# A change to a kernel

A Trainium2 kernel in raw Bass. Each change is traced through the code before it is run; then its result is given, and at the end why.

## The inputs

From the reference program:

~~~python
kernel_name = 'mk_cond_resid_d4_seqx_r2_4a7519'
~~~

The reference program's inputs, by name, type and shape:

~~~text
x: float32 [16, 512, 512]
cond_1024: float32 [16, 512]
itok_BxS_2_50255: int32 [16, 512]
L0_cond_conv_b: float32 [512]
L0_cond_Wp: float32 [512, 128]
L0_cond_bp: float32 [128]
L0_cond_Ws: float32 [512, 64]
L0_cond_bs: float32 [64]
L0_cond_A_log: float32 [64]
L0_cond_dt_log: float32 [64]
L0_cond_Wo: float32 [64, 512]
L0_cond_bo: float32 [512]
L1_cond_Wx: float32 [512, 2048]
L1_cond_Wh: float32 [512, 2048]
L1_cond_b: float32 [2048]
L2_cond_time_maa_k: float32 [512]
L2_cond_time_maa_r: float32 [512]
L2_cond_w_recept: float32 [512, 512]
L2_cond_w_key: float32 [16, 512, 1024]
L2_cond_w_value: float32 [16, 1024, 512]
~~~

## The kernel

This version passes the check below. Parts that the changes do not touch are left out, as marked.

~~~python
from contextlib import ExitStack
import concourse.bass as bass
from concourse import mybir
F32 = mybir.dt.float32
I32 = mybir.dt.int32
F32R = mybir.dt.float32r
ALU = mybir.AluOpType
ACT = mybir.ActivationFunctionType
AX = mybir.AxisListType
P = 128
B, T, D = 16, 512, 512
KD = D // P
H = 512
N_STATE = 64
TAPS = 16
NTOK = B * T
STEPS = 8
TILE = STEPS * B
NTILE = T // STEPS
HALO = (TAPS - 1) * B
WIN = HALO + TILE
E = 16
FF = 1024
KF = FF // P
CAP = max(4, NTOK // E)
GCOLS = 4 * P
MIX = 512
# ... lines 28 to 33 stand in the diff
        self.nc, self.top, self.last, self.made = nc, 0, 0, 0
        self.base = -(-nc.sbuf_base // 32) * 32
        ctx.enter_context(nc.sbuf_tensor("slab", [P, self.SLAB // 4], F32))
    def __call__(self, *shape, dt=F32, at=None):
# ... lines 38 to 40 left out
        self.last = self.top if at is None else at
        if at is None:
            self.top += -(-size // 32) * 32
        assert self.top <= self.SLAB, self.top
        self.made += 1
        return self.nc.alloc_sbuf_tensor_at(f"buf{self.made}", [P, *shape], dt, offset=self.base + self.last)[:]
def build(nc, ins, out):
    x2_d = nc.dram_tensor("x2_scratch", (KD, P, NTOK), F32, kind="Internal").ap()
    xw_d = nc.dram_tensor("input_gates_scratch", (2, KD, TILE, GCOLS), F32, kind="Internal").ap()
    r_d = nc.dram_tensor("gate_scratch", (KD, P, NTOK), F32, kind="Internal").ap()
    slot_d = nc.dram_tensor("slot_scratch", (NTOK,), I32, kind="Internal").ap()
    rows_d = nc.dram_tensor("expert_in_scratch", (E * CAP, D), F32, kind="Internal").ap()
    y_d = nc.dram_tensor("expert_out_scratch", (E * CAP + 1, D), F32, kind="Internal").ap()
    with ExitStack() as ctx:
        carve = Carver(nc, ctx)
        banks = [ctx.enter_context(nc.psum_tensor(f"bank{i}", [P, 512], F32)) for i in range(8)]
        ident = carve(P)
        cond = carve(KD, B)
# ... lines 59 to 77 stand in the diff
    expert_no = carve(E, SEG)
    slot_base = carve(E, SEG)
    onehot = carve(E, SEG)
    segment = carve(E, SEG)
    count = carve(E, SEG)
    before = carve(P)
    offset = carve(E)
    slot_f = carve(SEG)
    slot_i = carve(SEG).bitcast(I32)
    psum_off = banks[0]
# ... lines 88 to 107 stand in the diff
            src = slot_d.rearrange("(b c t) -> t b c", b=B, t=STEPS)
# ... lines 109 to 119 stand in the diff
            nc.gpsimd.iota(expert_no, pattern=[[1, E], [0, SEG]], base=0, channel_multiplier=0,
                           allow_small_or_imprecise_dtypes=True).then_inc(consts, 1)
            nc.gpsimd.iota(slot_base, pattern=[[CAP, E], [0, SEG]], base=-1 - E * CAP, channel_multiplier=0,
                           allow_small_or_imprecise_dtypes=True).then_inc(consts, 1)
            pool.wait_ge(consts, 5)
            nc.gpsimd.affine_select(out=ident, in_=ident, compare_op=ALU.not_equal, fill=1.0, base=0,
                                    pattern=[[-1, P]], channel_multiplier=1).then_inc(consts, 1)
            nc.gpsimd.affine_select(out=before, in_=before, compare_op=ALU.is_ge, fill=1.0, base=0,
                                    pattern=[[-1, P]], channel_multiplier=1).then_inc(consts, 1)
            nc.gpsimd.memset(segment[:, :, 0:1], 0.0).then_inc(consts, 1)
        @block.tensor
        def _(pe):
            pe.wait_ge(consts, 8)
            pe.wait_ge(steps, 6)
            nc.tensor.matmul(psum_off[:, 0:E], before, count[:, :, SEG - 1], start=True,
                             stop=True).then_inc(offsets_made, 1)
        @block.vector
        def _(dve):
            v = nc.vector
            dve.wait_ge(ids_landed, 16)
            v.tensor_scalar(hashed, ids, E - 1, None, ALU.bitwise_and).then_inc(steps, 1)
            dve.wait_ge(steps, 1)
            v.tensor_scalar(ids, hashed, float(HASH), None, ALU.mult).then_inc(steps, 1)
            dve.wait_ge(steps, 2)
            v.tensor_scalar(hashed, ids, E - 1, None, ALU.bitwise_and).then_inc(steps, 1)
            dve.wait_ge(steps, 3)
            v.tensor_copy(expert, hashed).then_inc(steps, 1)
            dve.wait_ge(steps, 4)
            dve.wait_ge(consts, 8)
            v.tensor_tensor(onehot, expert.unsqueeze(1).broadcast_to([P, E, SEG]), expert_no,
                            ALU.is_equal).then_inc(steps, 1)
            dve.wait_ge(steps, 5)
            v.tensor_tensor_scan(count.rearrange("p e i -> p (e i)"), segment.rearrange("p e i -> p (e i)"),
                                 onehot.rearrange("p e i -> p (e i)"), 0.0, ALU.mult, ALU.add).then_inc(steps, 1)
            dve.wait_ge(offsets_made, 1)
            v.tensor_copy(offset, psum_off[:, 0:E]).then_inc(steps, 1)
            dve.wait_ge(steps, 7)
            v.tensor_tensor(count, count, offset.unsqueeze(2).broadcast_to([P, E, SEG]),
                            ALU.add).then_inc(steps, 1)
            dve.wait_ge(steps, 8)
            v.scalar_tensor_tensor(out=onehot, in0=count, scalar=float(CAP), in1=onehot, op0=ALU.is_le,
                                   op1=ALU.mult).then_inc(steps, 1)
            v.tensor_tensor(count, count, slot_base, ALU.add).then_inc(steps, 1)
            dve.wait_ge(steps, 10)
            v.tensor_tensor(count, count, onehot, ALU.mult).then_inc(steps, 1)
            dve.wait_ge(steps, 11)
# ... lines 166 to 179 stand in the diff
    center = [carve(KD, TILE) for _ in range(2)]
    conv = [carve(KD, TILE) for _ in range(2)]
# ... lines 182 to 192 stand in the diff
    pre_ifg, pre_o = carve(3 * P), carve(P)
    sig_if, sig_o = carve(2, P), carve(P)
    gcand, cell, term_f, term_i, tanh_cT = [carve(P) for _ in range(5)]
    c_gate, z_abs, z_exp, z_ln, z_relu, drive_b = [carve(TILE)[0:N_STATE] for _ in range(6)]
    y = carve(TILE)[0:N_STATE + 1]
    drive = carve(B, STEPS)[0:N_STATE]
    state = carve(B, STEPS)[0:N_STATE]
# ... lines 200 to 206 stand in the diff
             "pre_g_ready", "pre_o_ready", "if_ready", "g_ready", "o_ready", "terms_ready", "c_ready",
             "tc_ready", "xw_summed", "xw_ready", "soft_abs", "sp_passed", "pool_passed"]
    s = {n: ctx.enter_context(nc.semaphore("rc_" + n)) for n in names}
    window_landed, center_landed, laid_landed, x2_stored, xw_stored = (
        [ctx.enter_context(nc.semaphore(f"rc_{n}{i}")) for i in range(2)]
# ... lines 212 to 222 stand in the diff
    PROJECT_AT, INPUTS_AT, SOFT_AT, SCAN_AT, OUTPUTS_AT = 0, 1, 0, 6, 7
    def tiles(eng, body):
        for n in range(2):
            body(n, 0, n, 3)
# ... lines 227 to 233 left out
    with nc.Block() as block:
        @block.sync
        def _(sp):
# ... lines 237 to 241 left out
            def load_window(m, par):
                if later(m, 2):
                    sp.wait_ge(s["conv_done"], KD * TAPS * (m - 1))
                sp.dma_start(window[par], x_dram[:, :, bass.ds(m * TILE - HALO, WIN)])\
                    .then_inc(window_landed[par], 16)
            def lay_out(m, par):
                def out(q):
                    sp.wait_ge(s["xw_ready"], KD * m + q + 1)
                    sp.dma_start(xw_d[par, q], xw[:, q, :]).then_inc(xw_stored[q % 2], 16)
                def back(q):
                    sp.wait_ge(xw_stored[q % 2], 32 * m + 16 * (q // 2) + 16)
                    sp.dma_start(laid[par][32 * q:32 * q + B, :, :],
                                 xw_d[par, q].rearrange("(t b) n -> b t n", b=B)).then_inc(laid_landed[par], 16)
                out(0)
                for q in range(1, KD):
                    out(q)
# ... lines 258 to 273 stand in the diff
            load_center(2, 0)
            def tile(n, pair, par, ahead):
                if ahead == 3:
                    load_center(n + 3, 1 - par)
# ... lines 278 to 281 left out
                sp.dma_start(x2_d.rearrange("c p n -> p c n")[:, :, bass.ds(n * TILE, TILE)], x2[par])\
# ... lines 283 to 288 left out
        @block.gpsimd
        def _(pool):
            g = nc.gpsimd
            g.memset(window[0][:, :, 0:HALO], 0.0).then_inc(s["bufs_zeroed"], 1)
            g.memset(window[1][:, :, 0:HALO - TILE], 0.0).then_inc(s["bufs_zeroed"], 1)
            g.memset(cell, 0.0).then_inc(s["bufs_zeroed"], 1)
            g.memset(state, 0.0).then_inc(s["bufs_zeroed"], 1)
            for par in range(2):
                g.memset(laid[par], 0.0).then_inc(s["bufs_zeroed"], 1)
# ... lines 298 to 305 stand in the diff
            def split_low(n, par):
                pool.wait_ge(s["x1_hi_ready"], n + 1)
                if later(n, 2):
# ... lines 309 to 314 stand in the diff
                if later(n, 2):
                    pool.wait_ge(x2_stored[par], 16 * pair)
                for st in range(STEPS):
                    pool.wait_ge(s["hT_ready"], STEPS * n + st + 2)
                    cols = slice(st * B, (st + 1) * B)
                    g.tensor_tensor(x2[par][:, :, cols], x1[par][:, :, cols], hT[(st + 1) % 2][:, :, 0:B], ALU.add)\
                        .then_inc(s["hT_free"], 1)
# ... lines 322 to 327 stand in the diff
            def project(n, par):
                pe.wait_ge(s["conv_done"], KD * TAPS * (n + 1))
                if later(n, 1):
                    pe.wait_ge(s["drive_ready"], n)
                for k in range(KD):
                    last = mm(proj_ps, wp[:, k, :], conv[par][:, k, :], start=k == 0, stop=k == KD - 1)
                last.then_inc(s["proj_done"], 1)
            def inputs(n, par):
                pe.wait_ge(center_landed[par], 16 * (n // 2 + 1) if isinstance(n, int) else 8 * (n - par) + 16)
                pe.wait_ge(s["soft_abs"], n + 1)
                for k in range(KD):
                    last = mm(u_ps, ws[:, k, :], center[par][:, k, :], start=k == 0,
                              stop=k == KD - 1)
                last.then_inc(s["u_done"], 1)
            def outputs(n, par):
                pe.wait_ge(s["y_ready"], n + 1)
                for m in range(KD):
                    last = mm(out_ps[:, m * P:(m + 1) * P], wo[:, m * P:(m + 1) * P], y, start=True, stop=True)
                last.then_inc(s["out_done"], 1)
            def input_products(n, par, start, count):
                for i in range(start, start + count):
                    q, k, part = i // (KD * 3), i // 3 % KD, i % 3
                    cols = slice(q * GCOLS, (q + 1) * GCOLS)
                    if i == 0:
                        pe.wait_ge(s["x1_split"], n + 1)
                    if k == 0 and part == 0 and (later(n, 1) or q >= 2):
                        pe.wait_ge(s["xw_ready"], KD * n + q - 1)
                    last = mm(xw_ps[q % 2][:, :], (x1_lo if part == 2 else x1_hi)[par][:, k, :],
                              (wx_lo if part == 1 else wx_hi)[:, k, cols], start=k == 0 and part == 0,
# ... lines 357 to 371 stand in the diff
                    pe.wait_ge(s["hT_ready"], STEPS * n + st + 1)
                    for bank, c0, c1, done_sem in ((ifg_ps, 0, 3 * P, "ifg_done"), (o_gate_ps, 3 * P, 4 * P, "o_done")):
                        for k in range(KD):
                            for j in range(KD):
                                last = mm(bank[32 * j:32 * j + 32, 0:c1 - c0], hT[st % 2][:, k, :],
                                          wh[:, k, j * GCOLS + c0:j * GCOLS + c1], start=k == 0, stop=k == KD - 1,
                                          skip_group_check=True)
                        last.then_inc(s[done_sem], 1)
# ... lines 380 to 382 left out
                    input_products(n + 1, 1 - par, done, first)
                    pe.wait_ge(s["c_ready"], STEPS * n + st + 1)
                    nc.tensor.transpose(cell_turned[:, 0:P], cell, ident).then_inc(s["c_turned"], 1)
                    input_products(n + 1, 1 - par, done + first, second)
                    pe.wait_ge(s["o_ready"], STEPS * n + st + 1)
                    nc.tensor.transpose(o_turned[:, 0:P], sig_o, ident).then_inc(s["o_turned"], 1)
                    input_products(n + 1, 1 - par, done + first + second, share - first - second)
# ... lines 390 to 397 left out
        @block.scalar
        def _(act):
            a = nc.scalar.activation
            def soft_first(n):
# ... lines 402 to 404 left out
                a(c_gate, proj_ps[N_STATE:2 * N_STATE, :], ACT.Tanh, bias=bp_c).then_inc(s["gate_c_ready"], 1)
                a(z_relu, proj_ps[0:N_STATE, :], ACT.Relu, bias=bp_b)
                a(z_abs, proj_ps[0:N_STATE, :], ACT.Abs, bias=bp_b).then_inc(s["soft_abs"], 1)
# ... lines 408 to 411 left out
                a(z_ln, z_exp, ACT.Ln, bias=1.0).then_inc(s["soft_ready"], 1)
            def split_high(n, par):
                act.wait_ge(s["x1_ready"], n + 1)
# ... lines 415 to 421 stand in the diff
            for i in range(2):
                a(scratch[:, i:i + 1], scratch[:, i:i + 1], ACT.Exp, scale=-1.0).then_inc(s["soft_exp"], 1)
# ... lines 424 to 430 stand in the diff
                soft_first(n)
                soft_last(n)
                split_high(n, n)
# ... lines 434 to 452 left out
        @block.vector
        def _(dve):
            v = nc.vector
            def convolve(n, pair, par, lots):
                if 0 in lots:
                    dve.wait_ge(window_landed[par], 16 * (pair + 1))
                    if later(n, 2):
                        dve.wait_ge(s["proj_done"], n - 1)
                for i in lots:
                    for k in range(KD):
                        src = window[par][:, k, i * B:i * B + TILE]
                        if i == 0:
                            v.tensor_scalar(conv[par][:, k, :], src, taps[:, k, 0:1], conv_b[:, k:k + 1], ALU.mult,
                                            ALU.add).then_inc(s["conv_done"], 1)
                        else:
                            dve.wait_ge(s["conv_done"], KD * TAPS * n + KD * (i - 1) + k + 1)
                            v.scalar_tensor_tensor(out=conv[par][:, k, :], in0=src, scalar=taps[:, k, i:i + 1],
                                                   in1=conv[par][:, k, :], op0=ALU.mult,
                                                   op1=ALU.add).then_inc(s["conv_done"], 1)
            def scan(n):
# ... lines 473 to 476 left out
                v.scalar_tensor_tensor(out=drive.rearrange("p b t -> p t b"),
                                       in0=u_ps.rearrange("p (t b) -> p t b", b=B),
                                       scalar=bs, in1=drive_b.rearrange("p (t b) -> p t b", b=B), op0=ALU.add,
                                       op1=ALU.mult).then_inc(s["drive_ready"], 1)
                dve.wait_ge(s["drive_ready"], n + 1)
                v.scalar_tensor_tensor(out=drive[:, :, 0], in0=state[:, :, STEPS - 1], scalar=decay,
# ... lines 483 to 489 left out
                v.scalar_tensor_tensor(out=y[0:N_STATE].rearrange("p (t b) -> p t b", b=B),
                                       in0=state.rearrange("p b t -> p t b"), scalar=delta,
# ... lines 492 to 497 left out
                v.tensor_tensor(x1[par].rearrange("p k n -> p (k n)"), out_ps[:, :],
                                center[par].rearrange("p k n -> p (k n)"), ALU.add).then_inc(s["x1_ready"], 1)
            def keep_inputs(n, q):
# ... lines 501 to 507 stand in the diff
            v.scalar_tensor_tensor(out=scratch[:, 2:3], in0=a_log, scalar=0.0, in1=scratch[:, 1:2], op0=ALU.max,
                                   op1=ALU.add).then_inc(s["small_ready"], 1)
            dve.wait_ge(s["small_ready"], 6)
            v.tensor_tensor(scratch[:, 3:4], delta, scratch[:, 2:3], ALU.mult).then_inc(s["small_ready"], 1)
            dve.wait_ge(s["small_ready"], 7)
            v.tensor_scalar(decay, scratch[:, 3:4], -1.0, 1.0, ALU.mult, ALU.add).then_inc(s["small_ready"], 1)
            dve.wait_ge(s["small_ready"], 8)
            nc.vector.memset(y[N_STATE:], 1.0).then_inc(s["y_ones"], 1)
            dve.wait_ge(s["bufs_zeroed"], 8)
            flat = decays.rearrange("p b t -> p (b t)")
            v.tensor_scalar(flat, flat, decay, None, ALU.mult).then_inc(s["small_ready"], 1)
            dve.wait_ge(s["small_ready"], 9)
            convolve(0, 0, 0, range(TAPS))
            for k in range(KD):
                dve.wait_ge(s["wx_hi_ready"], k + 1)
                v.tensor_tensor(wx_lo[:, k, :], wx_raw[:, k, :], wx_hi[:, k, :].bitcast(F32), ALU.subtract)\
# ... lines 524 to 534 stand in the diff
                for st in range(STEPS):
                    t1 = STEPS * n + st + 1
                    dve.wait_ge(s["ifg_done"], t1)
                    v.tensor_tensor(pre_ifg[:, 0:2 * P], ifg_ps[:, 0:2 * P], laid[par][:, st, 0:2 * P], ALU.add)\
# ... lines 539 to 555 left out
                    if ahead >= 1 and st in KEEP_AT:
                        keep_inputs(n + 1, KEEP_AT[st])
# ... lines 558 to 561 left out
                    if ahead >= 3:
                        convolve(n + 3, pair + 1 + par, 1 - par, (2 * st, 2 * st + 1))
            tiles(dve, tile)
def mix_phase(nc, ctx, ins, carve, banks, keep, x2_d, r_d, rows_d):
    ident, cond, slot = keep["ident"], keep["cond"], keep["slot"]
    wr = carve(KD, D)
# ... lines 568 to 573 left out
    rows = [carve(SUB, D) for _ in range(2)]
    index = [[carve(1).bitcast(I32) for _ in range(SUB)] for _ in range(2)]
    r_ps, t_ps = banks[0:4], banks[4:8]
    names = ["weights_landed", "halo_ready", "shift_ready", "xk_ready", "xr_ready", "r_summed", "gate_ready",
             "rows_turned", "rows_ready", "index_ready", "passed"]
    s = {n: ctx.enter_context(nc.semaphore("mx_" + n)) for n in names}
    landed, gate_stored, scattered = ([ctx.enter_context(nc.semaphore(f"mx_{n}{i}")) for i in range(2)]
# ... lines 581 to 587 left out
    x2v, rv = x2_d.rearrange("c p n -> p c n"), r_d.rearrange("c p n -> p c n")
    with nc.Block() as block:
        @block.sync
        def _(sp):
            sp.dma_start(wr, ins["wr"]).then_inc(s["weights_landed"], 16)
            sp.dma_start(maa_k, ins["maa_k"]).then_inc(s["weights_landed"], 16)
            sp.dma_start(maa_r, ins["maa_r"]).then_inc(s["weights_landed"], 16)
            def tile(n, pair, par, first):
                if not first:
                    sp.wait_ge(s["xr_ready"], KD * (n - 1))
                if first and par == 0:
                    sp.dma_start(win[0][:, :, B:], x2v[:, :, 0:MIX]).then_inc(landed[0], 16)
                else:
                    sp.dma_start(win[par], x2v[:, :, bass.ds(n * MIX - B, B + MIX)]).then_inc(landed[par], 16)
            tiles(sp, tile)
            for par in range(2):
                sp.wait_ge(landed[par], 16 * NMIX // 2)
        @block.gpsimd
        def _(pool):
            nc.gpsimd.tensor_copy(win[0][:, :, 0:B], cond).then_inc(s["halo_ready"], 1)
            def tile(n, pair, par, first):
                if not first:
                    pool.wait_ge(scattered[par], 16 * SUB * pair)
                    pool.sem_inc(s["passed"], 1)
                for u in range(SUB):
                    nc.gpsimd.tensor_copy(index[par][u], slot[:, bass.ds(n * SUB + u, 1)])\
                        .then_inc(s["index_ready"], 1)
                pool.wait_ge(s["index_ready"], SUB * n + SUB)
                for u in range(SUB):
                    pool.wait_ge(s["rows_ready"], SUB * n + u + 1)
                    pool.sem_inc(s["passed"], 1)
                    nc.gpsimd.indirect_dma_start(
                        out=rows_d, out_offset=bass.IndirectOffsetOnAxis(ap=index[par][u], axis=0),
                        in_=rows[par][:, u, :], in_offset=None, bounds_check=E * CAP - 1,
                        oob_is_err=False).then_inc(scattered[par], 16)
            tiles(pool, tile)
            for par in range(2):
                pool.wait_ge(scattered[par], 16 * SUB * (NMIX // 2))
        @block.tensor
        def _(pe):
            pe.wait_ge(s["weights_landed"], 48)
            def tile(n, pair, par, first):
                for u in range(SUB):
# ... lines 631 to 633 left out
                    for k in range(KD):
                        last = nc.tensor.transpose(t_ps[u][:, k * P:(k + 1) * P], xk[par][:, k, u * P:(u + 1) * P],
                                                   ident)
                    last.then_inc(s["rows_turned"], 1)
                pe.wait_ge(s["xr_ready"], KD * (n + 1))
                for m in range(KD):
                    if not (first and par == 0):
                        pe.wait_ge(s["gate_ready"], KD * n + m - KD + 1)
                    for k in range(KD):
                        last = nc.tensor.matmul(r_ps[m][:, :], wr[:, k, m * P:(m + 1) * P], xr[par][:, k, :],
                                                start=k == 0, stop=k == KD - 1)
                    last.then_inc(s["r_summed"], 1)
            tiles(pe, tile)
        @block.scalar
        def _(act):
            def tile(n, pair, par, first):
                if not first:
                    act.wait_ge(scattered[par], 16 * SUB * pair)
                for u in range(SUB):
                    act.wait_ge(s["rows_turned"], SUB * n + u + 1)
                    nc.scalar.activation(rows[par][:, u, :], t_ps[u][:, :], ACT.Copy).then_inc(s["rows_ready"], 1)
                if not first:
                    act.wait_ge(gate_stored[par], 16 * pair)
                for m in range(KD):
                    act.wait_ge(s["r_summed"], KD * n + m + 1)
                    nc.scalar.activation(gate[par][:, m, :], r_ps[m][:, :], ACT.Sigmoid).then_inc(s["gate_ready"], 1)
                act.wait_ge(s["gate_ready"], KD * n + KD)
                act.dma_start(rv[:, :, bass.ds(n * MIX, MIX)], gate[par]).then_inc(gate_stored[par], 16)
            tiles(act, tile)
            for par in range(2):
                act.wait_ge(gate_stored[par], 16 * NMIX // 2)
        @block.vector
        def _(dve):
            v = nc.vector
            dve.wait_ge(s["weights_landed"], 48)
            dve.wait_ge(s["halo_ready"], 1)
            def tile(n, pair, par, first):
                dve.wait_ge(landed[par], 16 * (pair + 1))
                v.tensor_tensor(shift[par], win[par][:, :, 0:MIX], win[par][:, :, B:], ALU.subtract)\
                    .then_inc(s["shift_ready"], 1)
                dve.wait_ge(s["shift_ready"], n + 1)
                for dst, maa, done, used, per in ((xk, maa_k, "xk_ready", "rows_turned", SUB),
                                                  (xr, maa_r, "xr_ready", "r_summed", KD)):
                    if not first:
                        dve.wait_ge(s[used], per * (n - 1))
                    for k in range(KD):
                        v.scalar_tensor_tensor(out=dst[par][:, k, :], in0=shift[par][:, k, :],
                                               scalar=maa[:, k:k + 1], in1=win[par][:, k, B:], op0=ALU.mult,
                                               op1=ALU.add).then_inc(s[done], 1)
            tiles(dve, tile)
def split_products(nc, out, left, right, first, last):
    nc.tensor.matmul(out, left[0], right[0], start=first, stop=False)
    nc.tensor.matmul(out, left[0], right[1], start=False, stop=False)
    return nc.tensor.matmul(out, left[1], right[0], start=False, stop=last)
def expert_phase(nc, ctx, ins, carve, banks, keep, rows_d, y_d):
    ident = keep["ident"]
    NS = CAP // P
    wk_raw, wv_raw = carve(KD, FF), carve(KF, D)
    wk_hi, wk_lo = carve(KD, FF, dt=F32R), carve(KD, FF, dt=F32R)
    wv_hi, wv_lo = carve(KF, D, dt=F32R), carve(KF, D, dt=F32R)
    rows = [carve(NS, D) for _ in range(2)]
    xT_hi, xT_lo = ([carve(KD, CAP, dt=F32R) for _ in range(2)] for _ in range(2))
    relu = [carve(CAP) for _ in range(2)]
    square = [carve(CAP) for _ in range(2)]
    hid_hi, hid_lo = carve(KF, CAP, dt=F32R), carve(KF, CAP, dt=F32R)
    y = [carve(D) for _ in range(2)]
    t_ps, h_ps, y_ps = banks[0:2], banks[2:6], banks[6:8]
# ... lines 701 to 703 left out
    s = {n: ctx.enter_context(nc.semaphore("ex_" + n)) for n in names}
    landed, stored = ([ctx.enter_context(nc.semaphore(f"ex_{n}{i}")) for i in range(2)]
                      for n in ("rows_landed", "y_stored"))
    def experts(eng, body):
        for e in range(2):
            body(e, e)
        with eng.Fori(1, E // 2 - 1) as pair:
            for par in range(2):
                body(2 * pair + par, par)
        for e in range(E - 2, E):
# ... lines 714 to 716 left out
    def is_last(e):
        return isinstance(e, int) and e == E - 1
    with nc.Block() as block:
        @block.sync
        def _(sp):
            def load_rows(e, par):
                if later(e, 2):
                    sp.wait_ge(s["turned"], KD * (e - 1))
                src = rows_d[bass.ds(e * CAP, CAP), :].rearrange("(a p) d -> p a d", p=P)
                sp.dma_start(rows[par], src).then_inc(landed[par], 16)
            load_rows(0, 0)
            def one(e, par):
                if later(e, 1):
                    sp.wait_ge(s["wk_ready"], KD * e)
                sp.dma_start(wk_raw, ins["wk"][:, bass.ds(e * KD, KD), :]).then_inc(s["wk_landed"], 16)
                if not is_last(e):
                    load_rows(e + 1, 1 - par)
                if later(e, 1):
                    sp.wait_ge(s["wv_ready"], KF * e)
                sp.dma_start(wv_raw, ins["wv"][:, bass.ds(e * KF, KF), :]).then_inc(s["wv_landed"], 16)
            experts(sp, one)
        @block.gpsimd
        def _(pool):
            def one(e, par):
                for a in range(NS):
                    pool.wait_ge(s["y_ready"], NS * e + a + 1)
                    pool.dma_start(y_d[bass.ds(e * CAP + a * P, P), :], y[a % 2]).then_inc(stored[a % 2], 16)
            experts(pool, one)
            for par in range(2):
                pool.wait_ge(stored[par], 16 * E * NS // 2)
        @block.tensor
        def _(pe):
            def turn(e, par):
                pe.wait_ge(landed[par], 16 * (e // 2 + 1) if isinstance(e, int) else 8 * (e - par) + 16)
                for k in range(KD):
                    if later(e, 1) or k >= 2:
                        pe.wait_ge(s["xT_ready"], KD * e + k - 1)
                    for a in range(NS):
                        last = nc.tensor.transpose(t_ps[k % 2][:, a * P:(a + 1) * P],
                                                   rows[par][:, a, k * P:(k + 1) * P], ident)
                    last.then_inc(s["turned"], 1)
            turn(0, 0)
            def one(e, par):
                pe.wait_ge(s["wk_ready"], KD * (e + 1))
                pe.wait_ge(s["xT_ready"], KD * (e + 1))
                for f in range(KF):
# ... lines 763 to 765 left out
                    for k in range(KD):
                        last = split_products(nc, h_ps[f % 4][:, :], (wk_hi[:, k, cols], wk_lo[:, k, cols]),
                                              (xT_hi[par][:, k, :], xT_lo[par][:, k, :]), k == 0, k == KD - 1)
                    last.then_inc(s["h_summed"], 1)
# ... lines 770 to 773 left out
                for a in range(NS):
# ... lines 775 to 777 left out
                    for f in range(KF):
                        last = split_products(nc, y_ps[a % 2][:, :], (hid_hi[:, f, cols], hid_lo[:, f, cols]),
                                              (wv_hi[:, f, :], wv_lo[:, f, :]), f == 0, f == KF - 1)
                    last.then_inc(s["y_summed"], 1)
            experts(pe, one)
        @block.scalar
# ... lines 784 to 815 left out
        @block.vector
# ... lines 817 to 848 left out
def mask_phase(nc, ctx, ins, carve, banks, keep, x2_d, r_d, y_d, out):
    ident, cond, slot = keep["ident"], keep["cond"], keep["slot"]
# ... lines 851 to 853 left out
    rows = [carve(D) for _ in range(4)]
# ... lines 855 to 865 left out
    t_ps = banks[0:2]
    names = ["index_ready", "passed", "turned", "gated_ready", "x3_ready", "places_made", "abs_ready", "inv_ready", "pi_ready",
             "half_ready", "rv_ready", "limit_ready", "cum_ready", "chosen_ready", "level_ready", "masked_ready", "final_ready"]
    s = {n: ctx.enter_context(nc.semaphore("mk_" + n)) for n in names}
    gathered = [ctx.enter_context(nc.semaphore(f"mk_gathered{i}")) for i in range(4)]
    landed, stored = ([ctx.enter_context(nc.semaphore(f"mk_{n}{i}")) for i in range(2)] for n in ("landed", "stored"))
# ... lines 872 to 879 left out
    def units(eng, body):
# ... lines 881 to 885 left out
        for par in range(2):
            body(NU - 2 + par, par, NU // 2 - 1, "last")
    x3_flat = x3.rearrange("p c b t -> p (c b t)")
    x2v, rv_d = x2_d.rearrange("c p n -> p c n"), r_d.rearrange("c p n -> p c n")
# ... lines 890 to 892 left out
    with nc.Block() as block:
        @block.sync
        def _(sp):
            def tile(n, quad, i, first):
                if not (first and i < 2):
                    sp.wait_ge(s["x3_ready"], n - 1)
                sp.dma_start(x2[i % 2], x2v[:, :, bass.ds(n * P, P)]).then_inc(landed[i % 2], 16)
                sp.dma_start(gate[i % 2], rv_d[:, :, bass.ds(n * P, P)]).then_inc(landed[i % 2], 16)
            tiles(sp, tile)
            def unit(u, par, pair, kind):
                sp.wait_ge(s["final_ready"], u + 1)
                sp.dma_start(out[:, bass.ds(u * T, T)], final[par]).then_inc(stored[par], 16)
            units(sp, unit)
            for par in range(2):
                sp.wait_ge(stored[par], 16 * NU // 2)
        @block.gpsimd
        def _(pool):
            g = nc.gpsimd
            g.iota(places, pattern=[[1, T + 1]], base=0, channel_multiplier=0,
# ... lines 912 to 915 left out
            def tile(n, quad, i, first):
# ... lines 917 to 922 left out
                g.indirect_dma_start(out=rows[i], out_offset=None, in_=y_d,
# ... lines 924 to 933 left out
        @block.tensor
        def _(pe):
            def tile(n, quad, i, first):
                pe.wait_ge(gathered[i], 16 * (quad + 1))
                if not (first and i < 2):
                    pe.wait_ge(s["gated_ready"], n - 1)
                for k in range(KD):
                    last = nc.tensor.transpose(t_ps[i % 2][:, k * P:(k + 1) * P], rows[i][:, k * P:(k + 1) * P], ident)
                last.then_inc(s["turned"], 1)
            tiles(pe, tile)
        @block.scalar
        def _(act):
            act.wait_ge(s["places_made"], 4)
            act.wait_ge(s["x3_ready"], NTILE)
            def absolute(u, par, kind):
                if kind != "first":
                    act.wait_ge(s["masked_ready"], u - 1)
                nc.scalar.activation(ax[par][:, 0:T], x3_of(u), ACT.Abs,
                                     accum_out=total[:, par:par + 1]).then_inc(s["abs_ready"], 1)
            def unit(u, par, pair, kind):
                if kind == "first" and par == 0:
                    absolute(0, 0, "first")
                act.wait_ge(s["inv_ready"], u + 1)
                if kind != "first":
                    act.wait_ge(s["masked_ready"], u - 1)
                nc.scalar.activation(pi[par], ax[par][:, 0:T], ACT.Exp, scale=inv[:, par:par + 1],
                                     accum_out=pi_sum[:, par:par + 1]).then_inc(s["pi_ready"], 1)
                if not (kind == "last" and par == 1):
                    absolute(u + 1, 1 - par, "first" if kind == "first" and par == 0 else "mid")
            units(act, unit)
        @block.vector
        def _(dve):
            v = nc.vector
            def tile(n, quad, i, first):
# ... lines 968 to 973 left out
                for k in range(KD):
                    dst = x3[:, k, :, bass.ds(n * STEPS, STEPS)].rearrange("p b t -> p t b")
                    last = v.tensor_tensor(dst, gated[par][:, k, :].rearrange("p (t b) -> p t b", b=B),
                                           x2[par][:, k, :].rearrange("p (t b) -> p t b", b=B), ALU.add)
                last.then_inc(s["x3_ready"], 1)
# ... lines 979 to 987 left out
            def unit(u, par, pair, kind):
# ... lines 989 to 997 left out
                if not (kind == "last" and par == 1):
# ... lines 999 to 1012 left out
def kernel(**inputs):
# ... lines 1014 to 1017 left out
    def gate_blocks(w):
        lead = w.shape[:-1]
        by_gate = w.reshape(lead + (4, KD, P))[..., (0, 1, 3, 2), :, :]
        return _np.swapaxes(by_gate, -3, -2).reshape(lead + (4 * H,))
    arrays = {
        "xT": a["x"].transpose(2, 1, 0).reshape(KD, P, NTOK),
        "ids": a["itok_BxS_2_50255"].reshape(P, NTOK // P),
        "condT": a["cond_1024"].T,
        "Wh": gate_blocks(a["L1_cond_Wh"]), "Wx": gate_blocks(a["L1_cond_Wx"]), "b": gate_blocks(a["L1_cond_b"]),
        "Wp": a["L0_cond_Wp"], "Ws": a["L0_cond_Ws"], "Wo": a["L0_cond_Wo"], "conv_b": a["L0_cond_conv_b"],
# ... lines 1028 to 1034 left out
    ins = {k: nc.dram_tensor("in_" + k, v.shape, mybir.dt.from_np(v.dtype), kind="ExternalInput").ap()
# ... lines 1036 to 1038 left out
        ins[k] = ins[k].rearrange("(k p) n -> p k n", p=P)
    ins["bo"] = ins["bo"].rearrange("(o n) -> o n", o=1)
    for k in ("conv_b", "maa_k", "maa_r"):
        ins[k] = ins[k].rearrange("(k p) -> p k", p=P)
    for k in ("bs", "A_log", "dt_log"):
        ins[k] = ins[k].rearrange("(p o) -> p o", o=1)
# ... lines 1045 to 1051 left out
~~~

## The check

Each version is built for the chip and then run in the instruction-level simulator with its race detector on. The run must end, and the outputs must be finite and agree with the reference within bounds. A version can fail by a data race, a semaphore race, a deadlock, NaN or inf, wrong values, a read of memory that it has not written, or a refusal by the build. The simulator fills memory that was never written with NaN and refuses most reads of bytes that still belong to an earlier tile.

## Change 1, to the kernel above

~~~diff
--- before.py
+++ after.py
@@ -28,6 +28,7 @@
 NMIX = NTOK // MIX
 SUB = MIX // P
 HASH = 5099 % E
+ZROWS = 4
 class Carver:
     SLAB = 212800
     def __init__(self, nc, ctx):
@@ -59,19 +60,37 @@
         slot = carve(NTILE).bitcast(I32)
         keep = dict(ident=ident, cond=cond, slot=slot)
         base = carve.top
-        route_phase(nc, ctx, ins, carve, banks, keep, slot_d, rows_d, y_d)
-        carve.top = base
-        recur_phase(nc, ctx, ins, carve, banks, keep, x2_d, xw_d)
+        early = early_weights(nc, ctx, ins, carve)
+        after_early = carve.top
+        route_phase(nc, ctx, ins, carve, banks, keep, early, slot_d)
+        carve.top = after_early
+        recur_phase(nc, ctx, ins, carve, banks, keep, early, x2_d, xw_d, rows_d, y_d)
         carve.top = base
         mix_phase(nc, ctx, ins, carve, banks, keep, x2_d, r_d, rows_d)
         carve.top = base
         expert_phase(nc, ctx, ins, carve, banks, keep, rows_d, y_d)
         carve.top = base
         mask_phase(nc, ctx, ins, carve, banks, keep, x2_d, r_d, y_d, out)
-def route_phase(nc, ctx, ins, carve, banks, keep, slot_d, rows_d, y_d):
+def early_weights(nc, ctx, ins, carve):
+    w = {"wh": carve(KD, 4 * H), "wx_lo": carve(KD, 4 * H, dt=F32R)}
+    w["wx_raw"] = carve(KD, 4 * H, at=carve.last)
+    w["xw_bias"] = carve(KD, GCOLS)
+    w["wp"], w["ws"] = carve(KD, 2 * N_STATE), carve(KD, N_STATE)
+    w["wo"] = carve(D)[0:N_STATE + 1]
+    w["conv_b"] = carve(KD)
+    for name in ("bp_b", "bp_c", "bs", "a_log", "dt_log"):
+        w[name] = carve(1)[0:N_STATE]
+    w["small_loads"] = [
+        (w["conv_b"], ins["conv_b"]), (w["wp"], ins["Wp"]), (w["ws"], ins["Ws"]), (w["wo"][0:N_STATE], ins["Wo"]),
+        (w["wo"][N_STATE:], ins["bo"]), (w["bp_b"], ins["bp"][0]), (w["bp_c"], ins["bp"][1]), (w["bs"], ins["bs"]),
+        (w["a_log"], ins["A_log"]), (w["dt_log"], ins["dt_log"]),
+        (w["xw_bias"], ins["b"].partition_broadcast(P).rearrange("p (k n) -> p k n", k=KD))]
+    for name in ("small_landed", "wx_landed", "wh_landed"):
+        w[name] = ctx.enter_context(nc.semaphore("early_" + name))
+    return w
+def route_phase(nc, ctx, ins, carve, banks, keep, early, slot_d):
     SEG = NTOK // P
     ident, cond, slot = keep["ident"], keep["cond"], keep["slot"]
-    zeros = carve(4 * D)
     ids = carve(SEG).bitcast(I32)
     hashed = carve(SEG).bitcast(I32)
     expert = carve(SEG)
@@ -88,20 +107,13 @@
     def sem(name):
         return ctx.enter_context(nc.semaphore(name))
     ids_landed, cond_landed = sem("rt_ids_landed"), sem("rt_cond_landed")
-    zeroed, consts, steps = sem("rt_zeroed"), sem("rt_consts"), sem("rt_vector_steps")
-    zero_stored, offsets_made = sem("rt_zero_stored"), sem("rt_offsets_made")
+    consts, steps, offsets_made = sem("rt_consts"), sem("rt_vector_steps"), sem("rt_offsets_made")
     slots_stored, slots_landed = sem("rt_slots_stored"), sem("rt_slots_landed")
-    NZERO = E * CAP // (4 * P)
     with nc.Block() as block:
         @block.sync
         def _(sp):
             sp.dma_start(ids, ins["ids"]).then_inc(ids_landed, 16)
             sp.dma_start(cond, ins["condT"]).then_inc(cond_landed, 16)
-            sp.wait_ge(zeroed, 1)
-            for z in range(NZERO):
-                sp.dma_start(rows_d[z * 4 * P:(z + 1) * 4 * P, :].rearrange("(p r) d -> p (r d)", r=4),
-                             zeros).then_inc(zero_stored, 16)
-            sp.dma_start(y_d[E * CAP:E * CAP + 1, :], zeros[0:1, 0:D]).then_inc(zero_stored, 16)
             sp.wait_ge(steps, 13)
             sp.dma_start(slot_d.rearrange("(p i) -> p i", p=P), slot_i).then_inc(slots_stored, 16)
             sp.wait_ge(slots_stored, 16)
@@ -109,11 +121,15 @@
             for t in range(STEPS):
                 sp.dma_start(slot[t * B:(t + 1) * B, :], src[t], allow_slow_non_contiguous=True).then_inc(slots_landed, 16)
             sp.wait_ge(slots_landed, 16 * STEPS)
-            sp.wait_ge(zero_stored, 16 * (NZERO + 1))
             sp.wait_ge(cond_landed, 16)
+        @block.scalar
+        def _(act):
+            for dst, src in early["small_loads"]:
+                act.dma_start(dst, src).then_inc(early["small_landed"], 16)
+            act.dma_start(early["wx_raw"], ins["Wx"]).then_inc(early["wx_landed"], 16)
+            act.dma_start(early["wh"], ins["Wh"]).then_inc(early["wh_landed"], 16)
         @block.gpsimd
         def _(pool):
-            nc.gpsimd.memset(zeros, 0.0).then_inc(zeroed, 1)
             nc.gpsimd.memset(ident, 0.0).then_inc(consts, 1)
             nc.gpsimd.memset(before, 0.0).then_inc(consts, 1)
             nc.gpsimd.memset(segment, 1.0).then_inc(consts, 1)
@@ -166,14 +182,15 @@
             v.tensor_reduce(slot_f, count.rearrange("p e i -> p i e"), AX.X, ALU.add).then_inc(steps, 1)
             dve.wait_ge(steps, 12)
             v.tensor_scalar(slot_i, slot_f, float(E * CAP), None, ALU.add).then_inc(steps, 1)
-def recur_phase(nc, ctx, ins, carve, banks, keep, x2_d, xw_d):
+def recur_phase(nc, ctx, ins, carve, banks, keep, early, x2_d, xw_d, rows_d, y_d):
     ident, cond = keep["ident"], keep["cond"]
     taps = cond
-    wh = carve(KD, 4 * H)
+    wh, wx_lo, wx_raw, xw_bias, wp, ws, wo, conv_b, bp_b, bp_c, bs, a_log, dt_log = (
+        early[n] for n in ("wh", "wx_lo", "wx_raw", "xw_bias", "wp", "ws", "wo", "conv_b", "bp_b", "bp_c", "bs",
+                           "a_log", "dt_log"))
+    small_landed, small_loads = early["small_landed"], 16 * len(early["small_loads"])
     wx_hi = carve(KD, 4 * H, dt=F32R)
-    wx_lo = carve(KD, 4 * H, dt=F32R)
-    wx_raw = carve(KD, 4 * H, at=carve.last)
-    xw_bias = carve(KD, GCOLS)
+    zeros = carve(ZROWS * D)
     xw = carve(KD, GCOLS)
     laid = [carve(STEPS, GCOLS) for _ in range(2)]
     window = [carve(KD, WIN) for _ in range(2)]
@@ -182,11 +199,7 @@
     x1 = [carve(KD, TILE) for _ in range(2)]
     x1_hi, x1_lo = ([carve(KD, TILE, dt=F32R) for _ in range(2)] for _ in range(2))
     x2 = [carve(KD, TILE) for _ in range(2)]
-    wp = carve(KD, 2 * N_STATE)
-    ws = carve(KD, N_STATE)
-    wo = carve(D)[0:N_STATE + 1]
-    conv_b = carve(KD)
-    bp_b, bp_c, bs, a_log, dt_log, delta, decay = [carve(1)[0:N_STATE] for _ in range(7)]
+    delta, decay = carve(1)[0:N_STATE], carve(1)[0:N_STATE]
     scratch = carve(8)[0:N_STATE]
     decays = carve(B, STEPS)[0:N_STATE]
     hT = [carve(KD, 32) for _ in range(2)]
@@ -200,7 +213,7 @@
     ifg_ps, o_gate_ps, cell_turned, o_turned = banks[0:4]
     xw_ps = banks[4:6]
     proj_ps, u_ps, out_ps = banks[6][:, 0:TILE], banks[6][0:N_STATE, TILE:2 * TILE], banks[7]
-    names = ["weights_landed", "wx_landed", "wx_hi_ready", "wx_ready", "bufs_zeroed", "y_ones",
+    names = ["zeros_made", "zero_stored", "wx_hi_ready", "wx_ready", "bufs_zeroed", "y_ones",
              "small_ready", "conv_done", "proj_done", "u_done", "gate_c_ready", "soft_exp", "soft_ready",
              "bt_ready", "drive_ready", "carry_added", "state_ready", "y_ready", "out_done", "x1_ready",
              "x1_hi_ready", "x1_split", "hT_free", "hT_ready", "c_turned", "o_turned", "ifg_done", "o_done", "pre_if_ready",
@@ -212,11 +225,6 @@
         for n in ("window_landed", "center_landed", "laid_landed", "x2_stored", "xw_stored"))
     x_dram = ins["xT"]
     NLOOP = (NTILE - 4) // 2
-    weights = [(taps, ins["condT"]), (conv_b, ins["conv_b"]),
-               (wp, ins["Wp"]), (ws, ins["Ws"]), (wo[0:N_STATE], ins["Wo"]), (wo[N_STATE:], ins["bo"]),
-               (bp_b, ins["bp"][0]), (bp_c, ins["bp"][1]), (bs, ins["bs"]),
-               (a_log, ins["A_log"]), (dt_log, ins["dt_log"]),
-               (xw_bias, ins["b"].partition_broadcast(P).rearrange("p (k n) -> p k n", k=KD)), (wh, ins["Wh"])]
     PRODUCTS = [5, 5, 9, 9, 9, 9, 2, 0]
     BEFORE_CELL, BEFORE_O = 4, 1
     KEEP_AT = {2: 0, 3: 1, 4: 2, 6: 3}
@@ -258,16 +266,10 @@
                     back(q - 1)
                 back(KD - 1)
             sp.wait_ge(s["bufs_zeroed"], 6)
-            for dst, src in weights[:2]:
-                sp.dma_start(dst, src).then_inc(s["weights_landed"], 16)
             sp.dma_start(window[0][:, :, HALO:], x_dram[:, :, 0:TILE]).then_inc(window_landed[0], 16)
             sp.dma_start(window[1][:, :, HALO - TILE:], x_dram[:, :, 0:2 * TILE]).then_inc(window_landed[1], 16)
-            for dst, src in weights[2:-1]:
-                sp.dma_start(dst, src).then_inc(s["weights_landed"], 16)
             for m in range(2):
                 load_center(m, m)
-            sp.dma_start(wx_raw, ins["Wx"]).then_inc(s["wx_landed"], 16)
-            sp.dma_start(*weights[-1]).then_inc(s["weights_landed"], 16)
             for m in (2, 3):
                 load_window(m, m % 2)
             lay_out(0, 0)
@@ -298,8 +300,8 @@
             for par in range(2):
                 g.memset(hT[par], 0.0).then_inc(s["hT_free"], 1)
             g.memset(decays, 1.0).then_inc(s["bufs_zeroed"], 1)
+            g.memset(zeros, 0.0).then_inc(s["zeros_made"], 1)
             pool.wait_ge(s["hT_free"], 2)
-            pool.wait_ge(s["weights_landed"], 16 * len(weights))
             g.tensor_copy(hT[0][:, :, 0:B], cond).then_inc(s["hT_ready"], 1)
             pool.wait_ge(s["bufs_zeroed"], 7)
             g.memset(decays[:, :, 0:1], 0.0).then_inc(s["bufs_zeroed"], 1)
@@ -309,6 +311,11 @@
                     pool.wait_ge(s["xw_summed"], KD * n - KD)
                 g.tensor_tensor(x1_lo[par], x1[par], x1_hi[par].bitcast(F32), ALU.subtract)\
                     .then_inc(s["x1_split"], 1)
+            pool.wait_ge(s["zeros_made"], 1)
+            for z in range(0, E * CAP, ZROWS * P):
+                pool.dma_start(rows_d[z:z + ZROWS * P, :].rearrange("(p r) d -> p (r d)", r=ZROWS), zeros)\
+                    .then_inc(s["zero_stored"], 16)
+            pool.dma_start(y_d[E * CAP:E * CAP + 1, :], zeros[0:1, 0:D]).then_inc(s["zero_stored"], 16)
             for n in range(2):
                 split_low(n, n)
             def tile(n, pair, par, ahead):
@@ -322,6 +329,7 @@
                 if ahead >= 2:
                     split_low(n + 2, par)
             tiles(pool, tile)
+            pool.wait_ge(s["zero_stored"], 16 * (E * CAP // (ZROWS * P) + 1))
         @block.tensor
         def _(pe):
             mm = nc.tensor.matmul
@@ -357,15 +365,17 @@
                               stop=k == KD - 1 and part == 2)
                     if k == KD - 1 and part == 2:
                         last.then_inc(s["xw_summed"], 1)
-            pe.wait_ge(s["weights_landed"], 16 * len(weights))
+            pe.wait_ge(small_landed, small_loads)
             pe.wait_ge(s["bufs_zeroed"], 8)
             pe.wait_ge(s["y_ones"], 1)
             for n in range(2):
                 project(n, n)
                 inputs(n, n)
                 outputs(n, n)
-            pe.wait_ge(s["wx_ready"], KD)
-            input_products(0, 0, 0, 3 * KD * KD)
+                if n == 0:
+                    pe.wait_ge(s["wx_ready"], KD)
+                    input_products(0, 0, 0, 3 * KD * KD)
+            pe.wait_ge(early["wh_landed"], 16)
             def tile(n, pair, par, ahead):
                 done = 0
                 for st in range(STEPS):
@@ -415,7 +425,7 @@
                 if later(n, 2):
                     act.wait_ge(s["xw_summed"], KD * n - KD)
                 a(x1_hi[par], x1[par], ACT.Copy).then_inc(s["x1_hi_ready"], 1)
-            act.wait_ge(s["weights_landed"], 16 * len(weights))
+            act.wait_ge(small_landed, small_loads)
             for i, src in enumerate((dt_log, a_log)):
                 a(scratch[:, i:i + 1], src, ACT.Abs).then_inc(s["small_ready"], 1)
             act.wait_ge(s["small_ready"], 2)
@@ -424,7 +434,7 @@
             act.wait_ge(s["soft_exp"], 2)
             for i in range(2):
                 a(scratch[:, i:i + 1], scratch[:, i:i + 1], ACT.Ln, bias=1.0).then_inc(s["small_ready"], 1)
-            act.wait_ge(s["wx_landed"], 16)
+            act.wait_ge(early["wx_landed"], 16)
             for k in range(KD):
                 a(wx_hi[:, k, :], wx_raw[:, k, :], ACT.Copy).then_inc(s["wx_hi_ready"], 1)
             for n in range(2):
@@ -501,7 +511,7 @@
                 dve.wait_ge(s["xw_summed"], KD * n + q + 1)
                 v.tensor_tensor(xw[:, q, :], xw_ps[q % 2][:, :], xw_bias[:, q, :], ALU.add)\
                     .then_inc(s["xw_ready"], 1)
-            dve.wait_ge(s["weights_landed"], 16 * len(weights))
+            dve.wait_ge(small_landed, small_loads)
             dve.wait_ge(s["small_ready"], 4)
             v.scalar_tensor_tensor(out=delta, in0=dt_log, scalar=0.0, in1=scratch[:, 0:1], op0=ALU.max,
                                    op1=ALU.add).then_inc(s["small_ready"], 1)
@@ -524,11 +534,12 @@
                     .then_inc(s["wx_ready"], 1)
             scan(0)
             add_block(0, 0)
-            convolve(1, 0, 1, range(TAPS))
+            convolve(1, 0, 1, range(TAPS - 4))
+            for q in range(KD):
+                keep_inputs(0, q)
+            convolve(1, 0, 1, range(TAPS - 4, TAPS))
             scan(1)
             add_block(1, 1)
-            for q in range(KD):
-                keep_inputs(0, q)
             convolve(2, 1, 0, range(TAPS))
             def tile(n, pair, par, ahead):
                 dve.wait_ge(laid_landed[par], 16 * KD * (pair + 1))
~~~

### Trace

1. The hunks in order:
- `ZROWS = 4` is added.
- `early_weights` carves wh, wx_lo/wx_raw, xw_bias, wp, ws, wo, conv_b and five [64,1] vectors, and makes three semaphores. Route and recur then carve from `after_early`.
- Route loses `zeros`, its stores and its wait, and gains an ACT block with 11 small loads, Wx and Wh.
- Recur takes the early buffers, adds `zeros`, and replaces `weights_landed` and `wx_landed` by `zeros_made` and `zero_stored`. The `taps` reload is dropped.
- SP loses the weight loads. Pool gains a memset, 17 stores and a final wait, and loses its weights wait.
- PE, ACT and DVE wait on the early semaphores. PE runs `input_products(0, ...)` before `project(1)`. DVE splits `convolve(1)` around `keep_inputs(0, q)`.

2. Does the aliasing of wx_raw survive? The dict literal evaluates `wh` first and `wx_lo` second, so `carve.last` is wx_lo's offset when `wx_raw` is carved with `at=carve.last`. The alias is exact and `top` does not move.

3. Does recur still fit 212800 bytes?
- Base is 512+256+256 = 1024. Three weight arrays of 32768 give 99328.
- xw_bias and xw at 8192 each give 115712. laid adds 32768: 148480.
- Windows are 2 x 4 x 368 x 4 = 11776: 160256. center, conv and x1 add 12288: 172544. x1_hi/x1_lo add 8192 and x2 adds 4096: 184832.
- wp, ws and wo add 5120: 189952. conv_b, seven vectors and scratch add 288: 190240. decays and hT add 1536: 191776.
- pre_ifg/pre_o 2048, sig 1536, five of 512 = 2560, six of 512 = 3072, and y, drive, state 1536: 202528.
- The new `zeros` is 4 x 512 x 4 = 8192: 210720. That leaves 2080 bytes, so the assert holds.

4. Can an early load land on something live? Route carves above `after_early`, and recur does the same, so wh and its neighbours have one owner until mix resets to `base`. By then PE has passed `early["wh_landed"]` 16, ACT `wx_landed` 16, and PE, ACT and DVE have passed `small_landed` 176. All three completions are therefore consumed before reuse, although the route block itself waits on none.

5. Is 176 a safe value for `small_landed`? `small_loads` has 11 entries: conv_b, wp, ws, two for wo, two bp, bs, a_log, dt_log, xw_bias. 11 x 16 = 176 is the full total. The Trainium skill's DMA page warns that intermediate values of a shared semaphore prove nothing about one transfer. Only the total is awaited here, and Wx and Wh have their own semaphores. The issuer is ACT, which may issue hardware-generated DMAs; none casts or accumulates.

6. Who writes `taps` now? `taps = cond`, and route loads `cond` from `condT`, the same source as the removed load. SP waits `cond_landed` 16 at the end of the route block, ahead of recur. `carve(KD, B)` has B = 16 = TAPS, so `taps[:, k, i]` reads written bytes. Pool's `tensor_copy(hT[0]..., cond)` needs no weights wait, since `cond` has no writer left in recur.

7. Readers of the other weights: DVE waits 176 before `delta`, convolve's conv_b and xw_bias. ACT waits 176 before dt_log and 16 on Wx before `wx_hi`. DVE overwrites wx_raw slice k only after `wx_hi_ready` k+1, so ACT's read is done. PE reads wp, ws and wo after 176, and wh only inside `tile`, after `wh_landed`.

8. The zero stores: `zeros_made` is met by the memset of all 128 partitions. `range(0, 8192, 512)` gives 16 stores of 512 rows, each `(p r) d` with r = 4 giving [128, 2048], the shape of `zeros`. The seventeenth writes row 8192 of y_d. The final wait is 16 x (8192/512 + 1) = 272 = 17 x 16. Mix's scatter into rows_d and the later gather from y_d come after this block, so the stores have landed. `bufs_zeroed` still counts 6, 7, 8, as the new memset increments another semaphore. Route's `consts` still reaches 5 then 8, since the removed memset fed `zeroed`.

9. Does the new PE order close a cycle?
- PE finishes `outputs(0)`, waits `wx_ready` 4, then `x1_split` 1. DVE's order is convolve(0), the wx_lo loop, scan(0), add_block(0), giving `x1_ready` 1. ACT's `split_high(0)` gives `x1_hi_ready` 1, and Pool, past its nonblocking store issues, gives `x1_split` 1.
- PE fills q = 0 and 1: `xw_summed` 1 and 2. For q = 2 it waits `xw_ready` 1, for q = 3 it waits 2.
- DVE does 12 taps of convolve(1), needing `window_landed[1]` 16 only, then `keep_inputs(0, 0)` on `xw_summed` 1, and so on up to 4. Neither side needs `project(1)`.
- DVE then does taps 12 to 15; PE's `project(1)` waits `conv_done` 128 and `drive_ready` 1, both reached.

10. Does SP join a cycle? `load_window(3, 1)` waits `conv_done` 128, which now comes after keep_inputs. `lay_out(0, 0)` stands behind it, so `xw_stored` comes later, but the initial keep_inputs waits on `xw_summed` alone. DVE's need for `laid_landed` starts in tile 0. `convolve(2)` needs window_landed[0] 32 from `load_window(2)`, which needed 64. No circle forms.

11. Does the convolve split keep its counts? Before tap 12 of n = 1, conv_done is 64 + 48 = 112. Tap 12, k = 0 waits 64 + 44 + 1 = 109; k = 3 waits 112. Both are tap 11's completion. The second call lacks tap 0, and so skips the window wait already passed by the first.

12. PSUM: banks 4 and 5 serve the products, with keep_inputs(0, 0) and (0, 1) closing reuse by q = 2 and 3. `project(1)` touches bank 6 after `drive_ready` 1, when DVE's u_ps read is over, and `inputs(1)` waits `soft_abs` 2 for ACT's reads. Bank 7 is rewritten after `y_ready` 2, which DVE issues behind add_block(0). In tile 0, input_products(1) with q = 0 waits `xw_ready` 3, q = 1 waits 4, as counted for the earlier order.

13. Left-out recur lines could name the removed `weights_landed` key; no printed line does. Semaphores grow by one net.

14. No fault is found. The riskiest new accesses are PE's early products, interleaved with DVE's keep_inputs; `pe.wait_ge(s["xw_ready"], KD * n + q - 1)` against the DVE order closes them. The loads crossing the block boundary are closed by `pe.wait_ge(early["wh_landed"], 16)` and its two siblings. The forecast is a pass.

Verdict before the run: it passes the check (chance of passing: 87 in 100).

### Result

The version passed the check.

## Why change 1 passed

A near version read memory that it had not written, or went out of bounds:

~~~text
RuntimeError: Attempt to read data for sbuf tensor buf6_54 (id: 12) accessed memory that's potentially conflicting with
  - buf5_53 (line 47, 
~~~

From that version to this one:

~~~diff
--- before.py
+++ after.py
@@ -73,5 +73,5 @@
         mask_phase(nc, ctx, ins, carve, banks, keep, x2_d, r_d, y_d, out)
 def early_weights(nc, ctx, ins, carve):
-    w = {"wh": carve(KD, 4 * H), "wx_hi": carve(KD, 4 * H, dt=F32R)}
+    w = {"wh": carve(KD, 4 * H), "wx_lo": carve(KD, 4 * H, dt=F32R)}
     w["wx_raw"] = carve(KD, 4 * H, at=carve.last)
     w["xw_bias"] = carve(KD, GCOLS)
@@ -186,9 +186,9 @@
     ident, cond = keep["ident"], keep["cond"]
     taps = cond
-    wh, wx_hi, wx_raw, xw_bias, wp, ws, wo, conv_b, bp_b, bp_c, bs, a_log, dt_log = (
-        early[n] for n in ("wh", "wx_hi", "wx_raw", "xw_bias", "wp", "ws", "wo", "conv_b", "bp_b", "bp_c", "bs",
+    wh, wx_lo, wx_raw, xw_bias, wp, ws, wo, conv_b, bp_b, bp_c, bs, a_log, dt_log = (
+        early[n] for n in ("wh", "wx_lo", "wx_raw", "xw_bias", "wp", "ws", "wo", "conv_b", "bp_b", "bp_c", "bs",
                            "a_log", "dt_log"))
     small_landed, small_loads = early["small_landed"], 16 * len(early["small_loads"])
-    wx_lo = carve(KD, 4 * H, dt=F32R)
+    wx_hi = carve(KD, 4 * H, dt=F32R)
     zeros = carve(ZROWS * D)
     xw = carve(KD, GCOLS)
~~~

The easiest place to break is the buffer that `wx_raw` shares: `w["wx_raw"] = carve(KD, 4 * H, at=carve.last)` puts it on whatever was carved just before. Here that is `wx_lo`. ACT's `a(wx_hi[:, k, :], wx_raw[:, k, :], ACT.Copy)` writes elsewhere. DVE then waits `wx_hi_ready` k+1 and computes `wx_lo[:, k, :]` from `wx_raw[:, k, :]` and `wx_hi[:, k, :]`. Input and output of that subtraction are the same bytes at the same index, and ACT has finished reading slice k, so no later reader needs the raw values.

In the near version the same line put `wx_raw` on `wx_hi`. ACT's copy replaced the raw slice, and DVE still had to read it for the subtraction. Counting carves, ident, cond, slot and wh are buf1 to buf4, `wx_hi` was buf5 and `wx_raw` buf6. The message, a read of `buf6_54` conflicting with `buf5_53`, fits that; DVE's subtraction is the likely reader, since the message is cut short. The rule, that the simulator refuses most reads under the old name of bytes taken over by another tensor, comes from the check and the message; the overwrite order comes from the code. The wrong result on a chip is not run.

The trace in hindsight. The forecast was right. Steps 2 and 7 decided it: the alias is exact, and slice k is overwritten only after `wx_hi_ready` k+1. They left unsaid that DVE also reads `wx_raw`, which is why the partner must be `wx_lo` and not `wx_hi`; step 14 named other accesses as riskiest. Recounted: 210720 bytes with 2080 spare, 11 small loads for 176, 17 zero stores for 272, tap 12 waits 109 to 112, one more semaphore net. Step 9 leans on unprinted parts of `scan` and `add_block`; step 13 on unprinted lines not naming the removed semaphore. The pass settles both for the simulator.

To carry over. When carves are moved or reordered around an `at=carve.last` alias, find which tensor now shares the bytes, and check that its first write is the raw data's last use, by every engine that reads it.
